# A change to a kernel

A Trainium2 kernel in raw Bass. Each change is traced through the code before it is run; then its result is given, and at the end why.

## The inputs

From the reference program:

~~~python
kernel_name = 'mk_decoder_postln_d1_seqx_r4_0fdf3f'
~~~

The reference program's inputs, by name, type and shape:

~~~text
x: float32 [8, 512, 256]
ctx_512: float32 [8, 1024, 128]
L0_attn_W_qkv: float32 [256, 3072]
L0_attn_RF: float32 [16, 64, 64]
L0_attn_W_out: float32 [1024, 256]
L0_attn_b_out: float32 [256]
L0_xattn_Wk: float32 [256, 256]
L0_xattn_bk: float32 [256]
L0_xattn_Wq: float32 [256, 256]
L0_xattn_bq: float32 [256]
L0_xattn_Wv: float32 [256, 256]
L0_xattn_bv: float32 [256]
L0_xattn_Wck: float32 [128, 256]
L0_xattn_bck: float32 [256]
L0_xattn_Wcq: float32 [256, 256]
L0_xattn_bcq: float32 [256]
L0_xattn_Wcv: float32 [128, 256]
L0_xattn_bcv: float32 [256]
L0_xattn_Wp: float32 [256, 256]
L0_xattn_bp: float32 [256]
L0_ffn_gate_w: float32 [8, 256]
L0_ffn_gate_b: float32 [8]
L0_ffn_w1: float32 [8, 1024, 256]
L0_ffn_b1: float32 [8, 1024]
L0_ffn_w2: float32 [8, 256, 1024]
L0_ffn_b2: float32 [8, 256]
~~~

## The kernel

This version passes the check below. Parts that the changes do not touch are left out, as marked.

~~~python
import numpy as np
import concourse.bass as bass
from concourse import mybir
from contextlib import ExitStack
F32 = mybir.dt.float32
F32R = mybir.dt.float32r
BF16 = mybir.dt.bfloat16
I32 = mybir.dt.int32
U32 = mybir.dt.uint32
ALU = mybir.AluOpType
ACT = mybir.ActivationFunctionType
AX = mybir.AxisListType
P = 128
B, T, C = 8, 512, 256
NT = T // P
KC = C // P
LH, LD = 16, 64
LR = LH * LD
NPAIR = LH // 2
QUAD = 32
NQ = P // QUAD
XH, XD = 16, 16
TC_, CC = 1024, 128
NTC = TC_ // P
E, HID = 8, 1024
# ... lines 26 to 28 left out
SCALE = float(1.0 / np.sqrt(XD))
NEG = -1e30
HROW = 4 * XD
ZW = 32
HG = 2
HP = P // HG
VW = 2 * XD + 1
RW = XD + 1
JOBS = [("kf2", "D"), ("kf3", "D"), ("g0", "A"), ("ksum", "D"), ("norm", "D"),
# ... lines 38 to 45 left out
JN = {name: n for n, (name, _) in enumerate(JOBS)}
ACT_AT = {name: sum(w in "AB" for _, w in JOBS[:n + 1]) for n, (name, w) in enumerate(JOBS)}
DVE_AT = {name: sum(w in "DB" for _, w in JOBS[:n + 1]) for n, (name, w) in enumerate(JOBS)}
N_ACT, N_DVE = ACT_AT["gate"], DVE_AT["gate"]
STAGED = {"kc0": (0, 0, ("qc1", "q1")), "kc1": (1, 0, ("q0", "k1")), "qc0": (0, 0, ("kc0",)), "q0": (1, 0, ("kc1",)),
          "k0": (0, T, ("kc0",)), "qc1": (0, 0, ("qc0",)), "q1": (0, T, ("k0",)), "k1": (1, T, ("kc1",))}
LAST_STAGED = ("q0", "qc1", "q1", "k1")
# ... lines 53 to 62 stand in the diff
EXP_SELF = [[(0, 0)], [(1, 0), (3, 384)], [(2, 0)]]
NSELF = len(EXP_SELF)
NU = NSELF + NTC
# ... lines 66 to 110 stand in the diff
assert NTILE % 2 == 1
MAXT = B * T // TILE
CR = C + 1
# ... lines 114 to 117 left out
def decoder(nc, x, xT, ctxT, wqkT, wv_l, rf, w_out, b_out, wk, bk, wq, bq, wv, bv, wck, bck, wcq, bcq,
            wcv, bcv, wp, bp, gate_wT, gate_b, w1T, b1p, w2T, b2, ident_d, mask_qk, mask_kq, sel_d, fold_d,
            tri_d, iota_d, number_d, out, nb=B):
    x2d = nc.dram_tensor("x2d", [B * T, C], F32, kind="Internal").ap()
    xs = nc.dram_tensor("xs", [NTILE, TILE, CR], F32, kind="Internal").ap()
# ... lines 123 to 127 left out
def attentions(nc, x, xT, ctxT, wqkT, wv_l, rf, w_out, b_out, wk, bk, wq, bq, wv, bv, wck, bck,
               wcq, bcq, wcv, bcv, wp, bp, gate_wT, gate_b, ident_d, mask_qk, mask_kq, sel_d, fold_d,
               onehot, x2d, xs, nb):
    scr_k = {name: nc.dram_tensor(f"scr_{name}", [PAIRS, HB, XD, 2, w], F32, kind="Internal").ap()
             for name, w in (("k", T), ("kc", TC_))}
    scr_q = {name: nc.dram_tensor(f"scr_{name}", [PAIRS, HB, XD, 2, 2, T], F32, kind="Internal").ap()
             for name in ("q", "qc")}
    ctx = ExitStack()
    with ctx:
        def sb(name, shape, dt=F32):
            return ctx.enter_context(nc.sbuf_tensor(name, shape, dt))
        def sem(name):
            return ctx.enter_context(nc.semaphore(name))
        ident = sb("ident", [P, P])
# ... lines 142 to 169 left out
        xT_s = sb("xT_s", [P, KC, T])
        ctxT_s = sb("ctxT_s", [P, TC_])
        with nc.sbuf_tensor("big_a", [P, NPAIR * T], F32) as big_a, \
# ... lines 173 to 179 stand in the diff
        phik = big_b[:].rearrange("p (i r) -> p i r", i=NT)
        rfbd = big_a[:, 0:NPAIR * P].rearrange("p (j r) -> p j r", j=NPAIR)
        wqkT_s = big_b[:].rearrange("p (j c) -> p j c", j=2 * NPAIR)
# ... lines 183 to 201 left out
            pass
        hq4 = sb("hq4", [P, 2 * T], F32R)
# ... lines 204 to 216 stand in the diff
        yT_s = g_s[:, :, 0:T]
        lg = sb("lg", [P, NT, E])
# ... lines 219 to 225 stand in the diff
        s_wqk = sem("s_wqk")
        s_zrf = sem("s_zrf")
# ... lines 228 to 241 left out
        s_cross = [sem(f"s_cross{i}") for i in range(SLOTS)]
        s_self = [sem(f"s_self{i}") for i in range(SLOTS)]
        s_ring = sem("s_ring")
        s_red = sem("s_red")
        s_max = sem("s_max")
        s_mrow = sem("s_mrow")
        s_sc = sem("s_sc")
        s_exp = sem("s_exp")
        s_av = sem("s_av")
# ... lines 251 to 253 left out
        s_keep = sem("s_keep")
        s_ys = sem("s_ys")
# ... lines 256 to 258 left out
        def cur(b, per, k):
            return b * per + (per + k)
# ... lines 261 to 268 left out
        def _(sp):
# ... lines 270 to 296 left out
            for n, src in enumerate((bk, bck, bq, bcq)):
                sp.dma_start(bias_c[:, n, :], src.rearrange("(k p) -> p k", p=P),
                             allow_slow_non_contiguous=True).then_inc(s_const, 16)
            for dst, src in ((bo_bc, b_out), (bp_bc, bp), (bv_bc, bv), (bcv_bc, bcv), (gb_bc, gate_b)):
                const(dst[:], src.rearrange("(a c) -> a c", a=1).broadcast_to([P, dst.shape[1]]))
            sp.wait_ge(s_zsel, 1)
            for q in range(NQ):
                for dup in range(2):
                    for half in range(2):
                        row, head = q * QUAD + 4 * dup + 2 * half, 2 * (half * NQ + q)
                        sp.dma_start(sel_f[row:row + 2], sel_d[head:head + 2]).then_inc(s_sel, 16)
# ... lines 308 to 310 left out
            def store(b, name):
                stg, at, _ = STAGED[name]
                sp.wait_ge(s_dve, cur(b, N_DVE, DVE_AT[name]))
                half = slice(int(name[-1]) * PAIRS // 2, (int(name[-1]) + 1) * PAIRS // 2)
                if name[:-1] in scr_k:
                    to = scr_k[name[:-1]][half]
                    sp.dma_start(to.rearrange("p a r w t -> (p a r) w t"),
                                 stage[:, stg, :, at:at + to.shape[-1]].bitcast(F32)).then_inc(s_st[name], 16)
                else:
                    to = scr_q[name[:-1]][half]
# ... lines 321 to 323 left out
            def stored(b, names):
                for n in names:
                    sp.wait_ge(s_st[n], cur(b, ST[n], ST[n]))
# ... lines 327 to 334 stand in the diff
                    sp.sem_inc(s_pace, 1)
            def load_keys(name, p, at, done):
                src = scr_k[name][p].rearrange("a r w t -> (a r w) t")
                rows, cols = src.shape
                sp.dma_start(hk[p % SLOTS][:, at:at + cols].bitcast(F32),
                             src.unsqueeze(1).broadcast_to([rows, 2, cols])).then_inc(done, 16)
            def load_queries(name, p, at, done):
                sp.dma_start(hq[p % SLOTS][:, at:at + T].bitcast(F32),
                             scr_q[name][p].rearrange("a r w d t -> (a r w d) t")).then_inc(done, 16)
            def load_cross_keys(p):
                load_keys("kc", p, T, s_cross[p % SLOTS])
            def load_cross_queries(p):
                load_queries("qc", p, T, s_cross[p % SLOTS])
            def load_self(p):
                load_queries("q", p, 0, s_self[p % SLOTS])
                load_keys("k", p, 0, s_self[p % SLOTS])
            with sp.Fori(0, nb) as b:
                store(b, "kc0")
                stored(b, ("kc0",))
                for p in range(PAIRS // 2):
                    load_cross_keys(p)
                store(b, "kc1")
                for n in ("qc0", "q0", "k0"):
# ... lines 358 to 373 stand in the diff
                        free_slot(b, p)
                        load_cross_keys(p)
                    load_cross_queries(p)
                    load_self(p)
                    if p == PAIRS // 2 - 1:
# ... lines 379 to 390 left out
        def _(pool):
# ... lines 392 to 397 left out
            with pool.Fori(0, nb) as b:
                pool.wait_ge(s_x, (b + 1) * 48)
                pool.wait_ge(s_dve, cur(b, N_DVE, DVE_AT["proj1"] - N_DVE))
                for i in range(NT):
                    last = nc.gpsimd.tensor_tensor(xb[:, i, :], x_s[:, i, :], bo_bc[:], ALU.add)
                last.then_inc(s_xb, 1)
                pool.wait_ge(s_dve, cur(b, N_DVE, DVE_AT["kf1"] - N_DVE))
                nc.gpsimd.tensor_tensor(psum01, phik[:, 0, :], phik[:, 1, :], ALU.add).then_inc(s_psum, 1)
                pool.wait_ge(s_dve, cur(b, N_DVE, DVE_AT["kf3"]))
                nc.gpsimd.tensor_tensor(psum23, phik[:, 2, :], phik[:, 3, :], ALU.add).then_inc(s_psum, 1)
                pool.wait_ge(s_psum, cur(b, 3, 2))
                nc.gpsimd.tensor_tensor(psum01, psum01, psum23, ALU.add).then_inc(s_psum, 1)
                pool.wait_ge(s_tile, cur(b, NJ, JN["attn1"] + 1))
                pool.sem_inc(s_past, 1)
                nc.gpsimd.memset(vca[:, :, :, XD:ZW], 1.0).then_inc(s_vone, 1)
                pool.wait_ge(s_ln, cur(b, 2, 1))
                for i in range(NT):
                    last = nc.gpsimd.tensor_tensor(xb[:, i, :], x1[:, i, :], bp_bc[:], ALU.add)
                last.then_inc(s_xb, 1)
        @block.tensor
        def _(pe):
# ... lines 419 to 426 stand in the diff
                q, c = n // 2, n % 2
                for j in range(NPAIR):
                    last = mm(ps[n][:, j * P:(j + 1) * P], wqkT_s[:, q * NPAIR + j, c * P:(c + 1) * P],
                              rfbd[:, j, :], start=True, stop=True)
                last.then_inc(s_wprod, 1)
            def job(b, name, fill, act=None, dve=None):
# ... lines 433 to 435 left out
                former, who = JOBS[prev]
                a = [ACT_AT[former] - back * N_ACT] if who == "A" else []
                d = [DVE_AT[former] - back * N_DVE] if who != "A" else []
# ... lines 439 to 443 left out
                    pe.wait_ge(s_dve, cur(b, N_DVE, max(d)))
                fill(ps[n % 4]).then_inc(s_tile, 1)
# ... lines 446 to 466 stand in the diff
                        mm(pb[:, col:col + w], hq[i][at, t * P:(t + 1) * P], hk[i][at, 0:w], start=True, stop=False)
                        for half in range(2):
                            last = mm(pb[:, col + w - P:col + w], iden2[at, half, :], mqk2[at, half, :],
                                      start=False, stop=half == 1)
                else:
                    t, half = divmod(n, 2)
# ... lines 473 to 495 stand in the diff
                        for a, at in enumerate(rows):
                            mm(pb[a][:, col:col + w], hk[i][at, j * P:(j + 1) * P], hq[i][at, j * P:T],
                               start=True, stop=False)
                        for half in range(2):
# ... lines 500 to 536 stand in the diff
                    for a in range(2):
                        j = 2 * i + a
                        for c in range(KC):
                            last = mm(t[:, a * T:(a + 1) * T], wqf[:, c, j * P:(j + 1) * P],
# ... lines 541 to 543 left out
            def kfeat(i):
                def fill(t):
                    for half in range(2):
                        for c in range(KC):
                            last = mm(t[:, half * 512:(half + 1) * 512], xT_s[:, c, i * P:(i + 1) * P],
                                      wkf[:, c, half * 512:(half + 1) * 512], start=c == 0, stop=c == KC - 1)
# ... lines 550 to 553 left out
            for i in range(NQF):
                qfeat(i)(ps[JN[f"qf{i}"] % 4]).then_inc(s_tile, 1)
            assert (JN["kf0"] - JN["qf0"]) % 4 == 0 and (JN["kf1"] - JN["qf2"]) % 4 == 0
            pe.wait_ge(s_act, ACT_AT["qf0"])
            kfeat(0)(ps[JN["kf0"] % 4]).then_inc(s_tile, 1)
# ... lines 559 to 561 left out
            kfeat(1)(ps[JN["kf1"] % 4]).then_inc(s_tile, 1)
# ... lines 563 to 566 left out
            with pe.Fori(0, nb) as b:
# ... lines 568 to 648 left out
                def turn(src):
                    def fill(t):
                        for c in range(KC):
                            for i in range(NT):
                                last = tr(t[:, c * T + i * P:c * T + (i + 1) * P], src[:, i, c * P:(c + 1) * P], ident[:])
# ... lines 654 to 656 left out
                job(b, "x1T", turn(x1))
                def proj(w, m):
                    def fill(t):
                        for c in range(KC):
                            last = mm(t[:, 0:T], w[:, c, m * P:(m + 1) * P], x1T[:, c, :],
# ... lines 662 to 664 left out
                def rows(src, w, tiles=range(NT)):
                    def fill(t):
                        for n, i in enumerate(tiles):
                            for c in range(KC):
                                last = mm(t[:, n * C:(n + 1) * C], src[:, c, i * P:(i + 1) * P], w[:, c, :],
# ... lines 670 to 672 left out
                for m in range(2):
                    job(b, f"qc{m}", proj(wcq_s, m), act="x1T")
                    job(b, f"q{m}", proj(wq_s, m))
# ... lines 676 to 693 stand in the diff
                pe.wait_ge(s_x, (b + 2) * 48)
                for i in range(NQF):
# ... lines 696 to 698 left out
                job(b, "x2T", turn(x1))
                job(b, "kf1", kfeat(1))
                def gate(t):
                    for i in range(NT):
                        for c in range(KC):
                            last = mm(t[:, i * E:(i + 1) * E], x1T[:, c, i * P:(i + 1) * P], gw_s[:, c, :],
                                      start=c == 0, stop=c == KC - 1)
                    return last
                job(b, "gate", gate, act="x2T")
# ... lines 708 to 714 stand in the diff
                nc.scalar.activation(phiq[:, 2 * i:2 * i + 2, :], t[:].rearrange("p (a t) -> p a t", a=2),
                                     ACT.Relu).then_inc(s_act, 1)
            for i in range(NQF):
                act.wait_ge(s_tile, JN[f"qf{i}"] + 1)
                relu_q(i, ps[JN[f"qf{i}"] % 4])
            act.wait_ge(s_act, ACT_AT["qf3"])
            act.sem_inc(s_act, N_ACT - ACT_AT["qf3"])
            with act.Fori(0, nb) as b:
                def full(name):
                    act.wait_ge(s_tile, cur(b, NJ, JN[name] + 1))
                    return ps[JN[name] % 4]
                t = full("g0")
                nc.scalar.activation(g_s[:, 0, :], t[:], ACT.Copy).then_inc(s_act, 1)
# ... lines 728 to 737 left out
                tv = t[:].rearrange("p (j r) -> p j r", j=NPAIR)
                nc.scalar.activation(kvbd[0:LD, :, 0:LD], tv[0:LD, :, 0:LD], ACT.Copy)
                nc.scalar.activation(kvbd[LD:P, :, LD:P], tv[LD:P, :, LD:P], ACT.Copy).then_inc(s_act, 1)
                for k in range(2):
                    t = full(f"m{k}")
                    nc.scalar.activation(m_s[:, 4 * k:4 * k + 4, :], t[:].rearrange("p (a c) -> p a c", a=4),
                                         ACT.Copy).then_inc(s_act, 1)
                high_part("kc1", 1, 1, TC_)
                t = full("x1T")
                nc.scalar.activation(x1T[:], t[:].rearrange("p (c t) -> p c t", c=KC), ACT.Copy).then_inc(s_act, 1)
                for m in range(2):
# ... lines 749 to 781 stand in the diff
                    relu_q(i, full(f"qf{i}"))
                t = full("x2T")
                nc.scalar.activation(x1T[:], t[:].rearrange("p (c t) -> p c t", c=KC), ACT.Copy).then_inc(s_act, 1)
        @block.vector
        def _(dve):
            v = nc.vector
            steps = [0]
            NSTEP = 48
# ... lines 790 to 797 stand in the diff
                v.memset(t, 0.0)
            v.memset(mpad[:], 0.0)
# ... lines 800 to 802 left out
            v.memset(va[:], 1.0)
            for e in range(E):
                v.memset(rank8[:, e:e + 1], float(E - e))
            v.memset(zk[:], 0.0).then_inc(s_setup, 1)
# ... lines 807 to 810 left out
            for n, w in enumerate((wqf, wkf)):
                for c in range(KC):
                    dve.wait_ge(s_wprod, 2 * n + c + 1)
                    last = v.tensor_copy(w[:, c, :], ps[2 * n + c][:])
            last.then_inc(s_setup, 1)
            dve.wait_ge(s_const, 16 * LOADS)
            for n, dst in enumerate((iden2, mqk2, mkq2)):
# ... lines 818 to 824 stand in the diff
            v.tensor_scalar(rowin[:], rowno[:], QUAD - 1, None, ALU.bitwise_and).then_inc(s_rows, 1)
            dve.wait_ge(s_rows, 2)
            v.tensor_scalar(lowrow[:], rowin[:], 4.0, -1.0, ALU.is_ge, ALU.mult).then_inc(s_rows, 1)
# ... lines 828 to 830 left out
            for i in range(2):
                dve.wait_ge(s_tile, JN[f"kf{i}"] + 1)
                relu_k(i, ps[JN[f"kf{i}"] % 4])
            dve.wait_ge(s_dve, DVE_AT["kf1"])
            dve.sem_inc(s_dve, N_DVE - DVE_AT["kf1"])
            with dve.Fori(0, nb) as b:
                def step(ins):
                    steps[0] += 1
                    ins.then_inc(s_dstep, 1)
                    dve.wait_ge(s_dstep, b * NSTEP + steps[0])
                def full(name):
                    dve.wait_ge(s_tile, cur(b, NJ, JN[name] + 1))
                    return ps[JN[name] % 4]
# ... lines 844 to 847 left out
                for a in range(2):
                    for dup in range(2):
                        col, part = 4 * dup + a, slice(a * LD, (a + 1) * LD)
                        last = v.tensor_copy(kcols[part, :, col:col + (NQ - 1) * QUAD + 1:QUAD],
                                             t[part, 0:NPAIR].rearrange("p (h c) -> p h c", h=2))
# ... lines 853 to 857 left out
                v.scalar_tensor_tensor(rT[:], rhi[:].bitcast(F32), lowrow[:, 0:1], den[:], ALU.mult, ALU.add).then_inc(s_dve, 1)
                t = full("g1")
                v.tensor_copy(g_s[:, 1, :], t[:]).then_inc(s_dve, 1)
                def low_part(name, bias_n, m, w):
                    stg, at, _ = STAGED[name]
# ... lines 863 to 870 left out
                for k in range(4):
                    t = full(f"bc{k}")
                    v.tensor_tensor(phiq[:, 2 * k:2 * k + 2, :], phiq[:, 2 * k:2 * k + 2, :],
                                    t[:].rearrange("p (a t) -> p a t", a=2), ALU.mult).then_inc(s_dve, 1)
                def residual(name, half):
                    t = full(name)
                    i = slice(2 * half, 2 * half + 2)
                    v.tensor_tensor(r_s[:, i, :], t[:, 0:2 * C].rearrange("p (i c) -> p i c", i=2), xb[:, i, :],
                                    ALU.add).then_inc(s_dve, 1)
                    dve.wait_ge(s_dve, cur(b, N_DVE, DVE_AT[name]))
                    for i in range(2 * half, 2 * half + 2):
                        last = v.bn_stats(stats[:, i, :], r_s[:, i, :])
                    step(last)
                def layer_norm():
                    layer_norm_steps(v, step, r_s, x1, stats, mv, nwt, nwi, s_ln)
# ... lines 886 to 891 left out
                for k in range(2):
                    t = full(f"vc{k}")
                    for a in range(4):
                        last = v.tensor_tensor(vca[:, 4 * k + a, :, 0:XD],
                                               t[:, a * C:(a + 1) * C].rearrange("p (h d) -> p h d", h=XH),
                                               bcv_bc[:].rearrange("p (h d) -> p h d", h=XH), ALU.add)
# ... lines 898 to 904 left out
                for i in range(NT):
                    last = v.tensor_tensor(va[:, i, :, 0:XD],
# ... lines 907 to 951 stand in the diff
                layer_norm()
                for n in LAST_STAGED:
# ... lines 954 to 957 left out
                step(v.tensor_tensor(lg[:], t[:, 0:NT * E].rearrange("p (i e) -> p i e", i=NT),
                                     gb_bc[:].unsqueeze(1).broadcast_to([P, NT, E]), ALU.add))
                step(v.reduce_max(lmax[:], lg[:], AX.X))
                step(v.tensor_tensor(lw[:], lg[:], lmax[:].unsqueeze(2).broadcast_to([P, NT, E]), ALU.is_ge))
                step(v.tensor_tensor(lw[:], lw[:], rank8[:].unsqueeze(1).broadcast_to([P, NT, E]), ALU.mult))
                step(v.reduce_max(lmax[:], lw[:], AX.X))
                v.tensor_tensor(onehot[:, bass.ds(b * NT, NT), :], lw[:],
                                lmax[:].unsqueeze(2).broadcast_to([P, NT, E]), ALU.is_equal).then_inc(s_dve, 1)
            assert steps[0] == NSTEP, steps[0]
def layer_norm_steps(v, step, src, dst, stats, mv, nwt, nwi, done, n=NT):
    even, odd = stats[:, :, 1:3], stats[:, :, 4:6]
    v.tensor_tensor(mv[:, 0:2, :].rearrange("p w i -> p i w"), even, odd, ALU.add)
    step(v.tensor_tensor(mv[:, 2, :], stats[:, :, 1], stats[:, :, 4], ALU.subtract))
    v.tensor_scalar(mv[:, 0, :], mv[:, 0, :], 0.5, None, ALU.mult)
    v.tensor_scalar(mv[:, 1, :], mv[:, 1, :], 1.0 / C, LN_EPS, ALU.mult, ALU.add)
    step(v.scalar_tensor_tensor(mv[:, 3, :], mv[:, 2, :], 0.25, mv[:, 2, :], ALU.mult, ALU.mult))
    ve = nwt[:, 0, :]
    step(v.tensor_tensor(ve, mv[:, 1, :], mv[:, 3, :], ALU.add))
    step(v.tensor_scalar(nwi[:, 0, :], ve.bitcast(I32), 1, None, ALU.logical_shift_right))
    step(v.tensor_scalar(nwi[:, 1, :], nwi[:, 0, :], -1.0, float(0x5F3759DF), ALU.mult, ALU.add))
# ... lines 978 to 985 left out
        last = v.tensor_scalar(dst[:, i, :], src[:, i, :], mv[:, 0, i:i + 1], y0[:, i:i + 1],
                               ALU.subtract, ALU.mult)
    last.then_inc(done, 1)
def experts(nc, onehot, x2d, xs, w1T, b1p, w2T, b2, ident_d, tri_d, iota_d, number_d, out):
    ctx = ExitStack()
    with ctx:
        def sb(name, shape, dt=F32):
            return ctx.enter_context(nc.sbuf_tensor(name, shape, dt))
# ... lines 994 to 996 left out
        ident = sb("e_ident", [P, P])
# ... lines 998 to 1007 left out
        tiles = sb("tiles", [P, E])
# ... lines 1009 to 1031 left out
        py = [ctx.enter_context(nc.psum_tensor(f"py{i}", [P, TH, 512], F32)) for i in range(2)]
# ... lines 1033 to 1058 left out
        def _(sp):
# ... lines 1060 to 1070 left out
            def load_rows(t, i):
                e = sp.value_load(eid[0:1, bass.ds(t, 1)], min_val=0, max_val=E - 1)
                sp.dma_start(b2s[i][:], b2[bass.ds(e, 1)].broadcast_to([P, C])).then_inc(s_in[i], 16)
# ... lines 1074 to 1092 left out
        def _(pool):
# ... lines 1094 to 1126 left out
        def _(pe):
            mm, tr = nc.tensor.matmul, nc.tensor.transpose
# ... lines 1129 to 1132 left out
            mm(pr[:, 1, 0:J * E], ones[:], oh, start=True, stop=True).then_inc(s_cnt, 1)
            pe.sem_inc(s_h, 2 * NH2)
            pe.sem_inc(s_y, 1)
            def turn(i):
# ... lines 1137 to 1170 left out
        def _(act):
            act.sem_inc(s_ha, 2 * NH2)
            def copy_turned(i):
                nc.scalar.activation(xinT[i][:], px[:].rearrange("p (k t) -> p k t", k=KC), ACT.Copy).then_inc(s_xc, 1)
# ... lines 1175 to 1192 left out
        def _(dve):
            v = nc.vector
            steps = [0]
            def step(ins):
                steps[0] += 1
                ins.then_inc(s_step, 1)
                dve.wait_ge(s_step, steps[0])
# ... lines 1200 to 1224 left out
            first, firstrow = src, st[n % 2]
# ... lines 1226 to 1240 left out
            def tile(tt, i):
# ... lines 1242 to 1247 left out
                v.tensor_tensor(yr[:], py[i][:, :, 0:C], base[i][:], ALU.add).then_inc(s_yr, 1)
# ... lines 1249 to 1263 left out
def kernel(**inputs):
# ... lines 1265 to 1280 left out
    at = np.arange(P)
# ... lines 1282 to 1296 left out
    for name in _ORDER:
        arrays[f"in_{name}"] = c(a[name])
        args.append(nc.dram_tensor(f"in_{name}", a[name].shape, mybir.dt.from_np(a[name].dtype), kind="ExternalInput").ap())
    args.append(nc.dram_tensor("out_0", (B, T, C), F32, kind="ExternalOutput").ap())
# ... lines 1301 to 1303 left out
~~~

## The check

Each version is built for the chip and then run in the instruction-level simulator with its race detector on. The run must end, and the outputs must be finite and agree with the reference within bounds. A version can fail by a data race, a semaphore race, a deadlock, NaN or inf, wrong values, a read of memory that it has not written, or a refusal by the build. The simulator fills memory that was never written with NaN and refuses most reads of bytes that still belong to an earlier tile.

## Change 1, to the kernel above

~~~diff
--- before.py
+++ after.py
@@ -53,10 +53,8 @@
 ST = {n: 16 * (2 if n[0] == "q" else 1) for n in STAGED}
 HB = 2
 PAIRS = XH // HB
-QP = 2
-QH = QP * HB
-QUADS = XH // QH
 SLOTS = 5
+EARLY = 2
 SLOT_LOADS = [sum(p % SLOTS == i for p in range(PAIRS)) for i in range(SLOTS)]
 BANK = 512
 MAX_SELF = [[(3, 0)], [(2, 0), (0, 384)], [(1, 0)]]
@@ -66,45 +64,42 @@
 E_COLS = [512, 512, 256] + [BANK] * NTC
 NMU = 2 * NT + len(MAX_SELF)
 MBANKS = 3
-UNITS = QP * NU
-MAXES = QP * NMU * HB
-EBANKS = 4
-ERING = 2
+MAXES = NMU * HB
+ERING = 4
 AHEAD = 6
 ROW_AFTER = 4
 def heads_order():
     maxima = []
-    for g in range(QUADS):
-        maxima += [("max", g, m) for m in range(MAXES)]
-    for g in range(QUADS):
-        at = maxima.index(("max", g, MAXES - 1)) + 1 + (ROW_AFTER if g + 1 < QUADS else 0)
-        maxima.insert(at, ("row", g, 0))
+    for p in range(PAIRS):
+        maxima += [("max", p, m) for m in range(MAXES)]
+    for p in range(PAIRS):
+        at = maxima.index(("max", p, MAXES - 1)) + 1 + (ROW_AFTER if p + 1 < PAIRS else 0)
+        maxima.insert(at, ("row", p, 0))
     first = maxima.index(("row", 0, 0)) + 1 + (AHEAD - ROW_AFTER)
     order, maxima = maxima[:first], maxima[first:]
-    for g in range(QUADS):
+    for p in range(PAIRS):
         for n in range(NU):
-            for q in range(QP):
-                order.append(("exp", g, n * QP + q))
-                if (n, q) == (NSELF + 1, 0):
-                    order.append(("keep", g, 0))
-                if (n, q) == (1, 0) and g:
-                    order.append(("keep", g - 1, 1))
-                if (n, q) == (2, 0) and g:
-                    order += [("turn", g - 1, 0), ("turn", g - 1, 1)]
-                some = HB + (n == NU - 1 and q == 0)
-                order += maxima[:some]
-                maxima = maxima[some:]
-            if n or g:
-                order.append(("weigh", *(divmod(g * NU + n - 1, NU))))
+            order.append(("exp", p, n))
+            if n == 1 and p:
+                order.append(("keep", p - 1, 1))
+            if n == 3 and p:
+                order.append(("turn", p - 1, 0))
+            if n == NSELF + 2:
+                order.append(("keep", p, 0))
+            some = HB + (n == NU - 1)
+            order += maxima[:some]
+            maxima = maxima[some:]
+            if n or p:
+                order.append(("weigh", *divmod(p * NU + n - 1, NU)))
     assert not maxima
-    return order + [("weigh", QUADS - 1, NU - 1), ("keep", QUADS - 1, 1), ("turn", QUADS - 1, 0), ("turn", QUADS - 1, 1)]
+    return order + [("weigh", PAIRS - 1, NU - 1), ("keep", PAIRS - 1, 1), ("turn", PAIRS - 1, 0)]
 ORDER = heads_order()
 RING = [e for e in ORDER if e[0] in ("max", "row", "turn")]
 RING_AT = {e: n for n, e in enumerate(RING)}
 NRING, NRED = len(RING), sum(e[0] != "row" for e in RING)
 RED_AT = {e: sum(f[0] != "row" for f in RING[:n + 1]) for n, e in enumerate(RING)}
-NEXP = QUADS * UNITS * HB
-NKEEP = 2 * QUADS
+NEXP = PAIRS * NU
+NKEEP = 2 * PAIRS
 TILE = 256
 TH = TILE // P
 NTILE = (B * T + E * (TILE - 1)) // TILE
@@ -173,7 +168,7 @@
                 nc.sbuf_tensor("big_b", [P, NT * LR], F32) as big_b, \
                 nc.sbuf_tensor("big_c", [P, NTC * XH * ZW], F32) as big_c:
             pass
-        es = sb("es", [P, ERING, QP, HB * BANK])
+        es = sb("es", [P, ERING, HB * BANK])
         staged = sb("staged", [P, 2, 2, 2 * T], F32R)
         vca = sb("vca", [P, NTC, XH, ZW])
         phiq = big_a[:].rearrange("p (j t) -> p j t", j=NPAIR)
@@ -204,13 +199,13 @@
         va = sb("va", [P, NT, XH, ZW])
         hk = [sb(f"hk{i}", [P, T + TC_], F32R) for i in range(SLOTS - 1)] + [hk4]
         hq = [sb(f"hq{i}", [P, 2 * T], F32R) for i in range(SLOTS - 1)] + [hq4]
-        craw = [sb(f"craw{i}", [P, NT, QH, 3]) for i in range(2)]
+        craw = [sb(f"craw{i}", [P, NT, HB, 3]) for i in range(2)]
         mpad = sb("mpad", [P, NT, P])
         mrow = [sb(f"mrow{i}", [P, T], F32R) for i in range(2)]
-        minus = sb("minus", [P, 2 * QH], F32R)
-        zk = sb("zk", [P, 2, T])
-        rec = sb("rec", [P, 2 * NT, QH])
-        yn = sb("yn", [P, 2 * NT, QH, XD])
+        minus = sb("minus", [P, 2], F32R)
+        zk = sb("zk", [P, 2, T // 2])
+        rec = sb("rec", [P, 2 * NT * HB])
+        yn = sb("yn", [P, 2 * NT * HB, XD])
         y_s = sb("y_s", [P, NT, C])
         psum01 = y_s[:].rearrange("p i c -> p (i c)")
         psum23 = r_s[:].rearrange("p i c -> p (i c)")
@@ -219,7 +214,7 @@
         lmax = sb("lmax", [P, NT])
         lw = sb("lw", [P, NT, E])
         ps = [ctx.enter_context(nc.psum_tensor(f"ps{i}", [P, 2 * BANK], F32)) for i in range(4)]
-        ebank = [ps[2][:, 0:BANK], ps[2][:, BANK:2 * BANK], ps[3][:, 0:BANK], ps[3][:, BANK:2 * BANK]]
+        eslot = [ps[2], ps[3]]
         mbank = [ps[0][:, 0:BANK], ps[0][:, BANK:2 * BANK], ps[1][:, 0:BANK]]
         zbank = ps[1][:, BANK:2 * BANK]
         s_const = sem("s_const")
@@ -327,8 +322,7 @@
                     sp.sem_inc(s_pace, 1)
             def free_slot(b, p):
                 if p >= SLOTS:
-                    g, q = divmod(p - SLOTS, QP)
-                    sp.wait_ge(s_sc, cur(b, QUADS * UNITS, (g + 1) * UNITS - QP + q + 1))
+                    sp.wait_ge(s_sc, cur(b, NEXP, (p - SLOTS + 1) * NU))
                     sp.sem_inc(s_pace, 1)
                 if p == SLOTS - 1:
                     sp.wait_ge(s_tile, cur(b, NJ, JN["v"] + 1))
@@ -358,16 +352,16 @@
                     store(b, n)
                 sp.sem_inc(s_pace, 1)
                 stored(b, ("qc0",))
-                for p in range(QP):
+                for p in range(EARLY):
                     load_cross_queries(p)
                 stored(b, ("q0", "k0"))
-                for p in range(QP):
+                for p in range(EARLY):
                     load_self(p)
                 for n in ("qc1", "q1", "k1"):
                     store(b, n)
                 sp.sem_inc(s_pace, 1)
                 following = sp.snap((b + 1) % nb)
-                for p in range(QP, PAIRS):
+                for p in range(EARLY, PAIRS):
                     if p == PAIRS // 2:
                         stored(b, ("kc1", "qc1", "q1", "k1"))
                     if p >= PAIRS // 2:
@@ -419,8 +413,8 @@
             mm, tr = nc.tensor.matmul, nc.tensor.transpose
             pe.sem_inc(s_tile, JN["qf0"])
             pe.sem_inc(s_ring, NRING)
-            pe.sem_inc(s_sc, QUADS * UNITS)
-            pe.sem_inc(s_av, QUADS * NU)
+            pe.sem_inc(s_sc, NEXP)
+            pe.sem_inc(s_av, NEXP)
             pe.wait_ge(s_wqk, 16)
             pe.wait_ge(s_rf, 32)
             for n in range(4):
@@ -446,21 +440,20 @@
             def ring_slot(b, entry):
                 n = RING_AT[entry]
                 if n >= MBANKS:
-                    kind, g, _ = former = RING[n - MBANKS]
+                    kind, p, _ = former = RING[n - MBANKS]
                     if kind == "row":
-                        pe.wait_ge(s_mrow, cur(b, QUADS, g + 1))
+                        pe.wait_ge(s_mrow, cur(b, PAIRS, p + 1))
                     else:
                         pe.wait_ge(s_red, cur(b, NRED, RED_AT[former]))
                 return mbank[n % MBANKS]
-            def max_unit(b, g, m):
-                q, n, a = m // (NMU * HB), m // HB % NMU, m % HB
-                p = g * QP + q
+            def max_unit(b, p, m):
+                n, a = divmod(m, HB)
                 i = p % SLOTS
                 if (n, a) == (0, 0):
                     pe.wait_ge(s_cross[i], (b * SLOT_LOADS[i] + (p // SLOTS + 1)) * (2 * 16))
                 if (n, a) == (2 * NT, 0):
                     pe.wait_ge(s_self[i], (b * SLOT_LOADS[i] + (p // SLOTS + 1)) * (2 * 16))
-                pb, at = ring_slot(b, ("max", g, m)), slice(a * HROW, (a + 1) * HROW)
+                pb, at = ring_slot(b, ("max", p, m)), slice(a * HROW, (a + 1) * HROW)
                 if n >= 2 * NT:
                     for t, col in MAX_SELF[n - 2 * NT]:
                         w = (t + 1) * P
@@ -473,23 +466,21 @@
                     last = mm(pb, hq[i][at, T + t * P:T + (t + 1) * P],
                               hk[i][at, T + half * BANK:T + (half + 1) * BANK], start=True, stop=True)
                 last.then_inc(s_ring, 1)
-            def maxima_rows(b, g):
-                pb = ring_slot(b, ("row", g, 0))
-                pe.wait_ge(s_max, cur(b, QUADS, g + 1))
+            def maxima_rows(b, p):
+                pb = ring_slot(b, ("row", p, 0))
+                pe.wait_ge(s_max, cur(b, PAIRS, p + 1))
                 for t in range(NT):
                     last = tr(pb[:, t * P:(t + 1) * P], mpad[:, t, :], ident[:])
                 last.then_inc(s_ring, 1)
-            def exp_scores(b, g, u):
-                n, q = divmod(u, QP)
-                p = g * QP + q
-                i, k = p % SLOTS, (g * UNITS + u) * HB
-                if u == 0:
-                    pe.wait_ge(s_mrow, cur(b, QUADS, g + 1))
-                pe.wait_ge(s_exp, cur(b, NEXP, k + HB - EBANKS))
-                pb = [ebank[(k + a) % EBANKS] for a in range(HB)]
+            def exp_scores(b, p, n):
+                i, k = p % SLOTS, p * NU + n
+                if n == 0:
+                    pe.wait_ge(s_mrow, cur(b, PAIRS, p + 1))
+                pe.wait_ge(s_exp, cur(b, NEXP, k - 1))
+                pb = [eslot[k % 2][:, a * BANK:(a + 1) * BANK] for a in range(HB)]
                 rows = [slice(a * HROW, (a + 1) * HROW) for a in range(HB)]
-                neg = [minus[at, 2 * (q * HB + a) + (n >= NSELF):2 * (q * HB + a) + (n >= NSELF) + 1]
-                       .broadcast_to([HROW, P]) for a, at in enumerate(rows)]
+                w = int(n >= NSELF)
+                neg = [minus[at, w:w + 1].broadcast_to([HROW, P]) for at in rows]
                 if n < NSELF:
                     for j, col in EXP_SELF[n]:
                         w = T - j * P
@@ -500,37 +491,46 @@
                             for a, at in enumerate(rows):
                                 mm(pb[a][:, col:col + P], iden2[at, half, :], mkq2[at, half, :], start=False, stop=False)
                         for a, at in enumerate(rows):
-                            last = mm(pb[a][:, col:col + w], neg[a], mrow[g % 2][at, j * P:T], start=False, stop=True)
+                            last = mm(pb[a][:, col:col + w], neg[a], mrow[p % 2][at, j * P:T], start=False, stop=True)
                 else:
                     j = n - NSELF
                     for a, at in enumerate(rows):
                         mm(pb[a], hk[i][at, T + j * P:T + (j + 1) * P], hq[i][at, T:2 * T], start=True, stop=False)
                     for a, at in enumerate(rows):
-                        last = mm(pb[a], neg[a], mrow[g % 2][at, :], start=False, stop=True)
+                        last = mm(pb[a], neg[a], mrow[p % 2][at, :], start=False, stop=True)
                 last.then_inc(s_sc, 1)
-            def weigh(b, g, n):
-                if g == 0 and n == 0:
+            def weigh(b, p, n):
+                if p == 0 and n == 0:
                     pe.wait_ge(s_vone, b + 1)
                 if n == 0:
-                    pe.wait_ge(s_keep, cur(b, NKEEP, 2 * g))
+                    pe.wait_ge(s_keep, cur(b, NKEEP, 2 * p - (p > 0)))
                 if n == NSELF:
-                    pe.wait_ge(s_keep, cur(b, NKEEP, 2 * g + 1))
-                pe.wait_ge(s_exp, cur(b, NEXP, (g * UNITS + (n + 1) * QP) * HB))
-                e = es[:, (g * NU + n) % ERING]
-                for j, col in (EXP_SELF[n] if n < NSELF else [(n - NSELF, 0)]):
-                    w = T - j * P if n < NSELF else T
-                    for c in range(QH):
-                        q, a = divmod(c, HB)
-                        values = (va if n < NSELF else vca)[:, j, g * QH + c, :]
-                        last = mm(zbank[c * ZW:(c + 1) * ZW, T - w:T], values,
-                                  e[:, q, a * BANK + col:a * BANK + col + w],
-                                  start=n in (0, NSELF), stop=n in (NSELF - 1, NU - 1))
+                    pe.wait_ge(s_keep, cur(b, NKEEP, 2 * p))
+                pe.wait_ge(s_exp, cur(b, NEXP, p * NU + n + 1))
+                e, own = es[:, (p * NU + n) % ERING], n < NSELF
+                z = zbank[:, 0:T // 2] if own else zbank[:, T // 2:T]
+                for j, col in (EXP_SELF[n] if own else [(n - NSELF, 0)]):
+                    first = j if own else 0
+                    for f in range(2):
+                        tiles = [t for t in (f, f + 2) if t >= first]
+                        if not tiles:
+                            continue
+                        for a in range(HB):
+                            at = a * BANK + col + (tiles[0] - first) * P
+                            weights = e[:, at:at + P] if len(tiles) == 1 else \
+                                e[:, a * BANK + col:a * BANK + col + T].rearrange("p (c f t) -> p c f t", c=2, f=2)[:, :, f, :] \
+                                if first == 0 else e[:, at:at + 3 * P].rearrange("p (c t) -> p c t", c=3)[:, 0:3:2, :]
+                            row = (f * HB + a) * ZW
+                            last = mm(z[row:row + ZW, (2 - len(tiles)) * P:2 * P], (va if own else vca)[:, j, p * HB + a, :], weights,
+                                      start=n in (0, NSELF), stop=n in (NSELF - 1, NU - 1))
                 last.then_inc(s_av, 1)
-            def turn_results(b, g, w):
-                pb = ring_slot(b, ("turn", g, w))
-                pe.wait_ge(s_keep, cur(b, NKEEP, 2 * g + w + 1))
-                for t in range(NT):
-                    last = tr(pb[:, t * P:(t + 1) * P], zk[:, w, t * P:(t + 1) * P], ident[:])
+            def turn_results(b, p):
+                pb = ring_slot(b, ("turn", p, 0))
+                pe.wait_ge(s_keep, cur(b, NKEEP, 2 * p + 2))
+                for w in range(2):
+                    for c in range(2):
+                        col = (w * 2 + c) * P
+                        last = tr(pb[:, col:col + P], zk[:, w, c * P:(c + 1) * P], ident[:])
                 last.then_inc(s_ring, 1)
             def qfeat(i):
                 def fill(t):
@@ -676,18 +676,18 @@
                     job(b, f"k{m}", proj(wk_s, m))
                 job(b, "v", rows(x1T, wv_s))
                 pe.wait_ge(s_dve, cur(b, N_DVE, DVE_AT["v"]))
-                for kind, g, n in ORDER:
+                for kind, p, n in ORDER:
                     if kind == "max":
-                        max_unit(b, g, n)
+                        max_unit(b, p, n)
                     elif kind == "row":
-                        maxima_rows(b, g)
+                        maxima_rows(b, p)
                     elif kind == "exp":
-                        exp_scores(b, g, n)
+                        exp_scores(b, p, n)
                     elif kind == "weigh":
-                        weigh(b, g, n)
+                        weigh(b, p, n)
                     elif kind == "turn":
-                        turn_results(b, g, n)
-                pe.wait_ge(s_ys, cur(b, QUADS, QUADS))
+                        turn_results(b, p)
+                pe.wait_ge(s_ys, cur(b, PAIRS, PAIRS))
                 job(b, "yT", turn(y_s))
                 job(b, "proj0", rows(yT_s, wp_s, (0, 1)), act="yT")
                 job(b, "proj1", rows(yT_s, wp_s, (2, 3)))
@@ -708,7 +708,7 @@
         @block.scalar
         def _(act):
             act.sem_inc(s_act, ACT_AT["qf0"] - 1)
-            act.sem_inc(s_mrow, QUADS)
+            act.sem_inc(s_mrow, PAIRS)
             act.sem_inc(s_exp, NEXP)
             act.sem_inc(s_keep, NKEEP)
             def relu_q(i, t):
@@ -749,33 +749,31 @@
                     high_part(f"qc{m}", 3, m, T)
                     high_part(f"q{m}", 2, m, T)
                     high_part(f"k{m}", 0, m, T)
-                def maxima_rows(g):
-                    n = RING_AT["row", g, 0]
+                def maxima_rows(p):
+                    n = RING_AT["row", p, 0]
                     act.wait_ge(s_ring, cur(b, NRING, n + 1))
-                    if g >= 2:
-                        act.wait_ge(s_sc, cur(b, QUADS * UNITS, (g - 1) * UNITS))
-                    nc.scalar.activation(mrow[g % 2][:], mbank[n % MBANKS], ACT.Copy).then_inc(s_mrow, 1)
-                def exp_unit(g, u):
-                    n, q = divmod(u, QP)
-                    w, k, at = E_COLS[n], (g * UNITS + u) * HB, g * NU + n
-                    act.wait_ge(s_sc, cur(b, QUADS * UNITS, g * UNITS + u + 1))
-                    if q == 0:
-                        act.wait_ge(s_av, cur(b, QUADS * NU, at + 1 - ERING))
-                    nc.scalar.activation(es[:, at % ERING, q, :].rearrange("p (a c) -> p a c", a=HB)[:, :, 0:w],
-                                         ps[2 + k // HB % 2][:].rearrange("p (a c) -> p a c", a=HB)[:, :, 0:w],
-                                         ACT.Exp, scale=SCALE).then_inc(s_exp, HB)
-                def keep(g, w):
-                    act.wait_ge(s_av, cur(b, QUADS * NU, g * NU + (NU if w else NSELF)))
-                    if g and w == 0:
-                        act.wait_ge(s_ring, cur(b, NRING, RING_AT["turn", g - 1, 1] + 1))
-                    nc.scalar.activation(zk[:, w, :], zbank, ACT.Copy).then_inc(s_keep, 1)
-                for kind, g, n in ORDER:
+                    if p >= 2:
+                        act.wait_ge(s_sc, cur(b, NEXP, (p - 1) * NU))
+                    nc.scalar.activation(mrow[p % 2][:], mbank[n % MBANKS], ACT.Copy).then_inc(s_mrow, 1)
+                def exp_unit(p, n):
+                    w, k = E_COLS[n], p * NU + n
+                    act.wait_ge(s_sc, cur(b, NEXP, k + 1))
+                    act.wait_ge(s_av, cur(b, NEXP, k + 1 - ERING))
+                    nc.scalar.activation(es[:, k % ERING, :].rearrange("p (a c) -> p a c", a=HB)[:, :, 0:w],
+                                         eslot[k % 2][:].rearrange("p (a c) -> p a c", a=HB)[:, :, 0:w],
+                                         ACT.Exp, scale=SCALE).then_inc(s_exp, 1)
+                def keep(p, w):
+                    act.wait_ge(s_av, cur(b, NEXP, p * NU + (NU if w else NSELF)))
+                    if p and w == 0:
+                        act.wait_ge(s_ring, cur(b, NRING, RING_AT["turn", p - 1, 0] + 1))
+                    nc.scalar.activation(zk[:, w, :], zbank[:, w * T // 2:(w + 1) * T // 2], ACT.Copy).then_inc(s_keep, 1)
+                for kind, p, n in ORDER:
                     if kind == "row":
-                        maxima_rows(g)
+                        maxima_rows(p)
                     elif kind == "exp":
-                        exp_unit(g, n)
+                        exp_unit(p, n)
                     elif kind == "keep":
-                        keep(g, n)
+                        keep(p, n)
                 t = full("yT")
                 nc.scalar.activation(yT_s, t[:].rearrange("p (c t) -> p c t", c=KC), ACT.Copy).then_inc(s_act, 1)
                 for i in range(NQF):
@@ -790,8 +788,8 @@
             dve.sem_inc(s_dve, DVE_AT["kf0"] - 1)
             dve.sem_inc(s_ln, 2)
             dve.sem_inc(s_red, NRED)
-            dve.sem_inc(s_max, QUADS)
-            dve.sem_inc(s_ys, QUADS)
+            dve.sem_inc(s_max, PAIRS)
+            dve.sem_inc(s_ys, PAIRS)
             v.memset(rfbd, 0.0).then_inc(s_zrf, 1)
             v.memset(sel_f, 0.0).then_inc(s_zsel, 1)
             for t in (kvbd[:], blank):
@@ -818,7 +816,7 @@
                 v.tensor_copy(dst[:], cstage[:, n])
             for a in range(HB):
                 at = slice(a * HROW, (a + 1) * HROW)
-                v.tensor_scalar(minus[at], ident[at, a * HROW:a * HROW + 2 * QH], -1.0, None, ALU.mult)
+                v.tensor_scalar(minus[at], ident[at, a * HROW:a * HROW + 2], -1.0, None, ALU.mult)
             dve.wait_ge(s_sel, 16 * SEL_DMA)
             v.tensor_copy(sel[:], sel_f).then_inc(s_setup, 1)
             dve.wait_ge(s_rows, 1)
@@ -907,45 +905,42 @@
                                            t[:, i * C:(i + 1) * C].rearrange("p (h d) -> p h d", h=XH),
                                            bv_bc[:].rearrange("p (h d) -> p h d", h=XH), ALU.add)
                 last.then_inc(s_dve, 1)
-                def reduce(g, m):
-                    s = RING_AT["max", g, m]
-                    q, n, a = m // (NMU * HB), m // HB % NMU, m % HB
-                    c = q * HB + a
+                def reduce(p, m):
+                    s = RING_AT["max", p, m]
+                    n, a = divmod(m, HB)
                     dve.wait_ge(s_ring, cur(b, NRING, s + 1))
                     pb = mbank[s % MBANKS]
                     if n >= 2 * NT:
                         for t, col in MAX_SELF[n - 2 * NT]:
-                            last = v.reduce_max(craw[g % 2][:, t, c:c + 1, 2], pb[:, col:col + (t + 1) * P], AX.X)
+                            last = v.reduce_max(craw[p % 2][:, t, a:a + 1, 2], pb[:, col:col + (t + 1) * P], AX.X)
                     else:
                         t, half = divmod(n, 2)
-                        last = v.reduce_max(craw[g % 2][:, t, c:c + 1, half], pb, AX.X)
+                        last = v.reduce_max(craw[p % 2][:, t, a:a + 1, half], pb, AX.X)
                     last.then_inc(s_red, 1)
                     if m == MAXES - 1:
-                        dve.wait_ge(s_red, cur(b, NRED, RED_AT["max", g, m]))
-                        if g:
-                            dve.wait_ge(s_ring, cur(b, NRING, RING_AT["row", g - 1, 0] + 1))
-                        raw = [craw[g % 2][:, :, :, w].unsqueeze(2).broadcast_to([P, NT, 2, QH]) for w in range(3)]
-                        rows = mpad[:].rearrange("p t (d c) -> p t d c", d=2)
-                        v.tensor_copy(rows[:, :, :, 0:2 * QH - 1:2], raw[2])
-                        v.tensor_tensor(rows[:, :, :, 1:2 * QH:2], raw[0], raw[1], ALU.max).then_inc(s_max, 1)
-                def results(g, w):
-                    s = RING_AT["turn", g, w]
+                        dve.wait_ge(s_red, cur(b, NRED, RED_AT["max", p, m]))
+                        if p:
+                            dve.wait_ge(s_ring, cur(b, NRING, RING_AT["row", p - 1, 0] + 1))
+                        raw = [craw[p % 2][:, :, :, w] for w in range(3)]
+                        rows = mpad[:].rearrange("p t (a c) -> p t a c", a=HB)
+                        v.tensor_copy(rows[:, :, :, 0], raw[2])
+                        v.tensor_tensor(rows[:, :, :, 1], raw[0], raw[1], ALU.max).then_inc(s_max, 1)
+                def results(p):
+                    s = RING_AT["turn", p, 0]
                     dve.wait_ge(s_ring, cur(b, NRING, s + 1))
-                    tv = mbank[s % MBANKS].rearrange("p (i h d) -> p i h d", i=NT, h=QH)
-                    part = slice(w * NT, (w + 1) * NT)
-                    step(v.reciprocal(rec[:, part], tv[:, :, :, XD]))
-                    v.tensor_tensor(yn[:, part], tv[:, :, :, 0:XD],
-                                    rec[:, part].unsqueeze(3).broadcast_to([P, NT, QH, XD]), ALU.mult).then_inc(s_red, 1)
-                    if w:
-                        dve.wait_ge(s_red, cur(b, NRED, RED_AT["turn", g, w]))
-                        v.tensor_tensor(y_s[:, :, g * QH * XD:(g + 1) * QH * XD].rearrange("p i (h d) -> p i h d", h=QH),
-                                        yn[:, 0:NT], yn[:, NT:2 * NT], ALU.add).then_inc(s_ys, 1)
-                        dve.wait_ge(s_ys, cur(b, QUADS, g + 1))
-                for kind, g, n in ORDER:
+                    tv = mbank[s % MBANKS].rearrange("p (n d) -> p n d", d=ZW)
+                    step(v.reciprocal(rec[:], tv[:, :, XD]))
+                    v.tensor_tensor(yn[:], tv[:, :, 0:XD], rec[:].unsqueeze(2).broadcast_to([P, 2 * NT * HB, XD]),
+                                    ALU.mult).then_inc(s_red, 1)
+                    dve.wait_ge(s_red, cur(b, NRED, RED_AT["turn", p, 0]))
+                    rows = yn[:].rearrange("p (w t a) d -> p w t (a d)", w=2, t=NT)
+                    v.tensor_tensor(y_s[:, :, p * HB * XD:(p + 1) * HB * XD], rows[:, 0], rows[:, 1], ALU.add).then_inc(s_ys, 1)
+                    dve.wait_ge(s_ys, cur(b, PAIRS, p + 1))
+                for kind, p, n in ORDER:
                     if kind == "max":
-                        reduce(g, n)
+                        reduce(p, n)
                     elif kind == "turn":
-                        results(g, n)
+                        results(p)
                 dve.wait_ge(s_xb, cur(b, 2, 2))
                 residual("proj0", 0)
                 residual("proj1", 1)
~~~

### Trace

1. Hunks in order.
- Constants: quads become pairs. PAIRS=8, NU=11, NMU=11, MAXES=22, NEXP=88, NKEEP=16, ERING=4, EARLY=2.
- `heads_order`: events are per pair, with one turn per pair.
- Buffers: `es` [P,4,1024], `craw`, `minus` [P,2], `zk` [P,2,256], `rec` [P,16], `yn` [P,16,16]. `eslot` is ps[2]/ps[3]; `zbank` stays one bank.
- sp: `free_slot` count and EARLY loops.
- PE: start values of s_sc and s_av; `max_unit`, `maxima_rows`, `exp_scores`, `weigh`, `turn_results`.
- ACT: `maxima_rows`, `exp_unit`, `keep` on half of zbank.
- DVE: `minus`, `reduce`, `results`, start values of s_max and s_ys.

2. Does the order list close? The maxima list has 8*22+8 = 184 entries. Row 0 sits at index 26, so `first` = 29. Each pair then takes 11*2+1 = 23. Before exp(p,0), 29+23p entries are out, and row p is at 26+23p (the last at 183). Row p therefore precedes exp(p,0), and 29+184 exceeds 184, so `assert not maxima` holds. weigh(p-1,10) comes after exp(p,0), keep(p-1,1) after exp(p,1), turn(p-1) after exp(p,3), keep(p,0) after exp(p,5).

3. Score slots. For k = p*11+n, PE waits `s_exp` for k-1 and writes slot k%2, so exp k-2 has drained that slot. With k=0, b=0 the wait is 87 against a start of 88. ACT waits `k + 1 - ERING` on s_av: weigh k-4 has finished with es slot k%4. Increments are now 1 each and NEXP is 88, consistent. The two heads' row tiles (rows 0-63 and 64-127) go to different banks of the slot. No overlap here.

4. Maxima path. `rows[:, :, :, 0]` fills mpad columns 0 and 64 with self maxima, and index 1 fills columns 1 and 65 with cross maxima. The transpose puts them on rows a*64 and a*64+1. `minus[at]` is -ident[at, a*64:a*64+2], so column w = 0 or 1 picks the right row. mrow[p%2] reuse waits s_sc (p-1)*11, all of pair p-2. mpad reuse waits for row p-1 in s_ring. Values agree.

5. Ring and slots. A former row waits s_mrow p+1; max and turn formers wait RED_AT, with one s_red increment per max and one per turn. `free_slot` for p=5 waits s_sc 11 above base, which is exp(0,10), the last reader of slot 0, since that pair's maxima come earlier on PE. Keys for p=5 are first wanted by max(5,0), which is listed while pair 3 is in exp, so the load is not waiting on later work. No cycle appears.

6. weigh indexing. n=0: j=0, first=0; f=0 gives tiles 0,2 and f=1 gives 1,3, from the (c f t) view. n=1, j=1: f=0 gives tile 2 at col 128, output 128:256; f=1 gives tiles 1,3 as blocks 0,2 of three. j=3: f=0 is skipped, and f=1 reads at 384. n=2, j=2: tiles 2 and 3 at 0 and 128. The output row (f*2+a)*32 starts one quadrant each. The operand is [128,2,128] against an output of 256 columns; the element counts match. The Trainium skill does not say whether a builder demands equal ranks.

7. Start flags. n=0 starts once per quadrant; n=3 starts once per quadrant and clears the bits of the whole bank in that quadrant. Does that spoil the own half? Its last matmul is n=2, and clearing leaves data alone. The next n=0 comes after weigh(p-1,10), so the cross half is finished too. Sums survive.

8. Results. zk[:, w, c*128:...] goes to column (w*2+c)*128, so tv index n runs over (w c f a), and t=2c+f gives (w t a). rec has 16 entries and y_s takes [P,4,32]. Each turn makes one `step`; eight turns replace 4*2, leaving NSTEP=48. zk[:,0] is rewritten only after turn p-1 in s_ring, and keep(p,1) follows on the same engine. Values are right.

9. zbank ordering, bytes first. weigh(p,0) waits `2 * p - (p > 0)`: for p=1 that is 1, so keep(0,0) is done and own columns 0:256 are free. weigh(p,3) waits 2p: for p=1 that is keep(0,1), so columns 256:512 are free. Same-byte overwrites are ordered.

10. Is the bank ordered as well? The old waits were 2g and 2g+1, so every copy out of zbank finished before the next PE write to it. The new ones are 2p-1 and 2p, one lower for each except the first n=0. Trace p=0: keep(0,0) on ACT waits s_av of 3 above base (weigh(0,2)) and reads `zbank[:, w * T // 2:(w + 1) * T // 2]`, columns 0:256, all 128 partitions. PE at weigh(0,3) waits s_keep at base plus 0, already met, and writes columns 256:512 of rows 0-127. weigh(0,4) waits only for exp(0,4). weigh(0,5) waits for exp(0,5), the instruction just before keep(0,0) on ACT. No wait puts weigh 3, 4 or 5 on one side of keep(0,0).

11. The other half: keep(0,1) reads columns 256:512 after weigh(0,10), while weigh(1,0) needs s_keep only at base+1 and exp(1,0), writing columns 0:256. keep(0,1) is listed after exp(1,1), so PE may write during the copy. This repeats for each pair.

12. What does that overlap mean? zbank is `ps[1][:, BANK:2 * BANK]`, 512 fp32 = 2048 bytes, one bank; the halves share it and all four quadrants. The Trainium skill's PSUM page says that a TensorE write and a ScalarE read in one bank and quadrant collide even at disjoint columns, with no arbitration and mostly wrong data for the reader, and that guarding must be by bank and quadrant. Elsewhere the traced slots (mbank, eslot) are handed over by whole banks; only zbank is split between two engines.

13. Forecast. Indices, counts and rings close on the printed lines, and no deadlock shows. The remaining fault is the unordered ACT read against PE writes in zbank, met first at keep(0,0) beside weigh(0,3) to weigh(0,5). If only bytes are compared, the halves are disjoint and the version would survive; with bank conflicts counted, it is expected to stop as a data race.

Verdict before the run: it fails with a data race (chance of passing: 40 in 100).

### Result

The version failed with a data race.

~~~text
PsumBankConflict: PSUM bank conflict (core 0): Activation READ(ps1) and the earlier PE WRITE(ps1) both use PSUM bank 3, partitions 0-31, and nothing orders them: the earlier instruction is PE instruction #329 and engine Activation is only synchronized with PE instructions through #322.
Prior Instruction I-968 :  PE Matmult wait:S[s_exp]>=R[PE_tmp_965] out=[dt.float32@ps1_set+768:[[1024, 32], [1, 256]]] in=[dt.float32@es_set:[[4096, 128], [256, 2], [1, 128]], dt.float32@vca_set+512:[[4096, 128], [1, 32]]] start_tensor_calc=False stop_tensor_calc=False tile_size=(128, 32) tile_position=(0, 0) 
Current Instruction I-3219 : ACT Activation wait:S[s_av]>=R[Activation_tmp_3194] out=[dt.float32@zk_set:[[512, 128], [1, 256]]] in=[dt.float32@ps1_set+512:[[1024, 128], [1, 256]], 0, 1, 0] func=ActivationFunctionType.Copy  update:S[s_keep]++1
~~~

## Trying a fix

Steps 10 to 12 found it: the Activation copy is keep(0,0), reading columns 0:256 (`zk_set`, `ps1_set+512`); PE instruction #329 is a cross `weigh` writing from `ps1_set+768`. Waiting for that keep before weigh(p,3) also requires listing keep(p,0) before exp(p,5).

~~~diff
--- before.py
+++ after.py
@@ -85,5 +85,5 @@
             if n == 3 and p:
                 order.append(("turn", p - 1, 0))
-            if n == NSELF + 2:
+            if n == NSELF + 1:
                 order.append(("keep", p, 0))
             some = HB + (n == NU - 1)
@@ -504,7 +504,7 @@
                     pe.wait_ge(s_vone, b + 1)
                 if n == 0:
-                    pe.wait_ge(s_keep, cur(b, NKEEP, 2 * p - (p > 0)))
+                    pe.wait_ge(s_keep, cur(b, NKEEP, 2 * p))
                 if n == NSELF:
-                    pe.wait_ge(s_keep, cur(b, NKEEP, 2 * p))
+                    pe.wait_ge(s_keep, cur(b, NKEEP, 2 * p + 1))
                 pe.wait_ge(s_exp, cur(b, NEXP, p * NU + n + 1))
                 e, own = es[:, (p * NU + n) % ERING], n < NSELF
~~~

Counts 2p and 2p+1 finish every `zbank` copy before the next half is written. The risk is deadlock: with the old listing, weigh(p,3) would wait on keep(p,0) behind exp(p,5), whose scores PE issues later. Listed after exp(p,4), the keep needs only weigh(p,2) and the turn of p-1, both earlier on PE. keep(p-1,1) already precedes the need of weigh(p,0). A hidden fault later in the run remains possible, but the indexing closes. Chance of passing: 88 in 100.

The patched version passed the check.

The run confirms that the counts 2p and 2p+1, with keep(p,0) listed earlier, close the race without deadlock; it was not run on a chip. The patch cures the fault and gives up one overlap: PE no longer fills one half of `zbank` during the copy of the other. The rest of the change stays.

The forecast's "needs only weigh(p,2) and the turn of p-1" covers the keep's own waits; ACT first runs exp(p,4), whose scores PE also issues earlier. No run tested the n == 0 count or the listing alone.

## Why change 1 failed

The copy and the writes use disjoint columns, so no byte is shared. The deciding rule, in the message and on the Trainium skill's PSUM page, goes by bank and quadrant. In the passing kernel `2 * g + 1` at n == NSELF made PE wait for the copy of the own sums, which there filled the whole of `zbank`.

The page reports errors and mostly wrong reads for a TensorE write beside a ScalarE read even at disjoint columns, so on a chip an overlap in time would be expected to raise that error and spoil the copy (not run).

The trace in hindsight. Steps 10 and 12 decided it: the lowered s_keep counts plus the bank-and-quadrant rule.

Step 10 is false in "No wait puts weigh 3, 4 or 5 on one side of keep(0,0)": weigh(0,3) precedes the exp(0,5) scores on PE, and ACT waits s_sc for those before keep(0,0). Only weigh(0,4) and weigh(0,5) are unordered. Step 13 repeats this in "weigh(0,3) to weigh(0,5)"; the write in the message, with `vca_set+512` (j=1, head 0), is the first matmul of weigh(0,4).

The result settles the doubt whether only bytes are compared: banks count. Step 6's doubt about ranks is settled too, since the program was built. Step 11's second collision, keep(0,1) beside weigh(1,0), was never reported, because the run stopped at the first; the patched version orders that pair by the count 2p at n == 0. Step 11's "This repeats for each pair" is too wide for that second collision: keep(7,1) follows the last weigh of the order, and turn(7) on PE waits for it, so the collision can occur for pairs 0 to 6 only.

To carry over. When a change leaves two engines using one PSUM bank in the same quadrant, be it at disjoint columns as here, check that waits order every such pair of accesses, and follow waits through neighbouring instructions to find which writes remain unordered.
